# A change to a kernel

A Trainium2 kernel in raw Bass. Each change is traced through the code before it is run; then its result is given, and at the end why.

## The inputs

From the reference program:

~~~python
kernel_name = 'mk_perceiver_d1_seqx_r4_843d24'
~~~

The reference program's inputs, by name, type and shape:

~~~text
x: float32 [32, 64, 256]
ctx_768: float32 [32, 1601, 192]
L0_xattn_Wq: float32 [256, 1024]
L0_xattn_Wkv: float32 [192, 2048]
L0_xattn_Wproj: float32 [1024, 256]
L0_xattn_bproj: float32 [256]
L0_attn_W_in: float32 [1024, 256]
L0_attn_conv_w: float32 [512, 4]
L0_attn_conv_b: float32 [512]
L0_attn_W_xproj: float32 [33, 512]
L0_attn_A_log: float32 [16]
L0_attn_D_param: float32 [512]
L0_attn_W_out: float32 [256, 512]
L0_ffn_gW1: float32 [256, 256]
L0_ffn_gb1: float32 [256]
L0_ffn_gW2: float32 [8, 256]
L0_ffn_gb2: float32 [8]
L0_ffn_eW1: float32 [8, 1024, 256]
L0_ffn_eb1: float32 [8, 1024]
L0_ffn_eW2: float32 [8, 256, 1024]
L0_ffn_eb2: float32 [8, 256]
~~~

## The kernel

This version passes the check below. Parts that the changes do not touch are left out, as marked.

~~~python
from contextlib import ExitStack
import numpy as np
import concourse.bass as bass
from concourse import mybir
F32 = mybir.dt.float32
F16 = mybir.dt.float16
ALU = mybir.AluOpType
ACT = mybir.ActivationFunctionType
AX_X = mybir.AxisListType.X
P = 128
B, T, C = 32, 64, 256
J, CTX = 1601, 192
H, DK = 16, 64
HP = H // 2
PAIR_TOK = 2 * T
NPAIR = B // 2
JT = J // P
JR = J - JT * P
JN = JT + 1
C1 = CTX - P
SCALE = DK ** -0.5
EPS = 1e-5
DI, DS, DC = 512, 16, 4
# ... lines 24 to 28 left out
def bank(psum, i, n=512):
    return psum[:, 512 * i:512 * i + n]
class LayerNorm:
    def __init__(self, nc, ctx, tag, X, ident, psum, xT, nhalf, xn=None):
        def sb(name, shape):
            return ctx.enter_context(nc.sbuf_tensor(f"{tag}_{name}", shape, F32))
        def sem(name):
            return ctx.enter_context(nc.semaphore(f"{tag}_{name}"))
        self.X, self.ident, self.psum, self.xT, self.nhalf = X, ident, psum, xT, nhalf
        self.stats = sb("stats", [P, NPAIR, 6])
        self.diff = sb("diff", [P, NPAIR])
        self.var = sb("var", [P, NPAIR])
        self.mean = sb("mean", [P, NPAIR])
        self.rstd = sb("rstd", [P, NPAIR])
        self.xn = xn if xn is not None else sb("xn", [P, NPAIR, C])
        self.stats_done = sem("stats_done")
        self.var_done = sem("var_done")
        self.rstd_done = sem("rstd_done")
        self.wrapped = sem("wrapped")
        self.normed = sem("normed")
        self.turned = sem("turned")
        self.kept = sem("kept")
    def statistics(self, dve):
        st = self.stats
        with dve.Fori(0, NPAIR // 8) as i:
            for u in range(8):
                n = i * 8 + u
                dve.bn_stats(st[:, bass.ds(n, 1), :].rearrange("p a s -> p (a s)"),
                             self.X[:, bass.ds(n, 1), :].rearrange("p a c -> p (a c)")).then_inc(self.stats_done, 1)
        dve.wait_ge(self.stats_done, NPAIR)
        dve.tensor_tensor(self.diff[:, :], st[:, :, 1], st[:, :, 4], ALU.subtract).then_inc(self.stats_done, 1)
        dve.tensor_tensor(self.mean[:, :], st[:, :, 1], st[:, :, 4], ALU.add).then_inc(self.stats_done, 1)
        dve.tensor_tensor(self.var[:, :], st[:, :, 2], st[:, :, 5], ALU.add).then_inc(self.stats_done, 1)
        dve.wait_ge(self.stats_done, NPAIR + 1)
        dve.scalar_tensor_tensor(self.rstd[:, :], self.diff[:, :], 0.25, self.diff[:, :], ALU.mult,
                                 ALU.mult).then_inc(self.stats_done, 1)
        dve.wait_ge(self.stats_done, NPAIR + 4)
        dve.tensor_scalar(self.mean[:, :], self.mean[:, :], 0.5, None, ALU.mult).then_inc(self.stats_done, 1)
        dve.scalar_tensor_tensor(self.diff[:, :], self.var[:, :], 1.0 / C, self.rstd[:, :], ALU.mult,
                                 ALU.add).then_inc(self.stats_done, 1)
        dve.wait_ge(self.stats_done, NPAIR + 6)
        dve.tensor_scalar(self.var[:, :], self.diff[:, :], EPS, None, ALU.add).then_inc(self.var_done, 1)
    def vector(self, dve):
        self.statistics(dve)
        dve.wait_ge(self.rstd_done, 1)
        for n in range(NPAIR):
            dve.tensor_scalar(self.xn[:, n, :], self.X[:, n, :], self.mean[:, n:n + 1], self.rstd[:, n:n + 1],
                              ALU.subtract, ALU.mult).then_inc(self.normed, 1)
    def gpsimd(self, pool):
        pool.wait_ge(self.var_done, 1)
        pool.tensor_tensor(self.rstd[:, :], self.var[:, :], self.nhalf[:, :], ALU.pow).then_inc(self.rstd_done, 1)
    def turn(self, pe, g):
        pe.wait_ge(self.normed, 2 * g + 2)
        if g >= 4:
            pe.wait_ge(self.kept, g - 3)
# ... lines 84 to 87 left out
        ins.then_inc(self.turned, 1)
    def keep(self, act, g):
        act.wait_ge(self.turned, g + 1)
        act.activation(self.xT[:, :, 2 * g * P:(2 * g + 2) * P].rearrange("p k (n t) -> p k n t", n=2),
                       bank(self.psum, 4 + g % 4).rearrange("p (n k t) -> p k n t", n=2, k=2),
                       ACT.Copy).then_inc(self.kept, 1)
# ... lines 94 to 101 left out
        half = Q0[:, :, :, :].rearrange("p s b n -> p (s b n)")
# ... lines 103 to 128 left out
def build(nc, a, out):
    with ExitStack() as top:
        def sem(name):
            return top.enter_context(nc.semaphore(name))
        def tensor_in(ctx):
            def sb(name, shape, dt=F32):
                return ctx.enter_context(nc.sbuf_tensor(name, shape, dt))
            return sb
        sb = tensor_in(top)
        psum = top.enter_context(nc.psum_tensor("psum", [P, 8 * 512], F32))
        X = sb("X", [P, NPAIR, C])
        ident = sb("ident", [P, P])
        nhalf = sb("nhalf", [P, NPAIR])
        xT = sb("xT", [P, 2, B * T + 2 * PAIR_TOK])
        XS = nc.dram_tensor("x_rows", (B * T, C), F32, kind="Internal").ap()
        with ExitStack() as mid:
            Q0 = tensor_in(mid)("Q0", [P, 4, 2, H * T], F16)
            ss = StateSpaceWeights(Q0, sem)
            attention(nc, a, sem, tensor_in, psum, X, ident, nhalf, xT, Q0, ss)
            state_space(nc, a, sem, tensor_in, psum, X, ident, nhalf, xT, XS, ss)
        experts(nc, a, out, sem, tensor_in, psum, X, ident, nhalf, xT)
# ... lines 150 to 156 stand in the diff
        qT = sb("qT", [P, HP, 2, PAIR_TOK], F16)
        Q = [Q0, sb("Q1", [P, 4, 2, H * T], F16)]
        yN = [sb(f"yN{i}", [P, JN, 2 * CTX], F16) for i in range(2)]
        yT = [sb(f"yT{i}", [P, 3, J + 1], F16) for i in range(2)]
# ... lines 161 to 169 stand in the diff
        Oh = [sb(f"Oh{i}", [P, 3 * P], F16) for i in range(2)]
        OT = sb("OT", [P, HP, 2, 3, P], F16)
        R = [sb(f"R{i}", [P, 2, 4, PAIR_TOK], F16) for i in range(2)]
        mx = sb("mx", [P, 4])
        nb = sb("nb", [P, 2])
        den = sb("den", [P, 4])
        rden = sb("rden", [P, 4])
        bpr = sb("bpr", [P, C])
# ... lines 178 to 193 stand in the diff
        psM = bank(psum, 7)
        wk_flat = WkD[:, :, :, :, :].rearrange("p w g h n -> p w (g h n)")
        CUTS = HP // 2
        def fold_bank(n):
            return bank(psum, 4 + n % 3).rearrange("p (g c) -> p g c", c=C)
# ... lines 199 to 204 left out
        piece_cut = sem("piece_cut")
        pad_set = sem("halves_padded")
        scored = sem("scored")
        maxed = sem("maxed")
        biased = sem("biased")
        expd = sem("expd")
        recip = sem("recip")
        hi_kept = sem("hi_kept")
        lo_kept = sem("lo_kept")
        hi_turned = sem("hi_turned")
        lo_turned = sem("lo_turned")
        summed = sem("summed")
        olo_kept = sem("olo_kept")
        normed = sem("normed")
        o_hi = sem("o_hi")
        o_kept = sem("o_kept")
        o_turned = [sem(f"o_turned{i}") for i in range(2)]
        valued = sem("valued")
# ... lines 223 to 232 left out
        NT = 16 * NPAIR
        BEHIND = 2
        def place(G):
            p, t = divmod(G, 16)
            b, tt = divmod(t, HP)
# ... lines 238 to 246 left out
        def _(sp):
            def load(K):
                be, part = divmod(K, PIECES)
                s, done = stage[K % RING], loaded[K % RING]
                yt, yn = a["ctxT"][be], a["ctxN"][be]
                if K >= RING:
                    sp.wait_ge(piece_cut, K - RING + 1)
                if part < 2:
                    cols = half_cols(part)
                    sp.dma_start(s[:, 0:cols.stop - cols.start], yt[0:P, cols]).then_inc(done, 16)
                elif part < 4:
                    cols = half_cols(part)
                    sp.dma_start(s[0:C1, 0:cols.stop - cols.start], yt[P:CTX, cols]).then_inc(done, 16)
                    sp.dma_start(s[C1:P, 0:cols.stop - cols.start], yt[P:CTX, cols]).then_inc(done, 16)
                elif part < 7:
                    m = 4 * (part - 4)
# ... lines 263 to 275 stand in the diff
            sp.dma_start(Wpr, a["Wproj"].rearrange("(g p) n -> p g n", p=P)).then_inc(wpr_in, 16)
# ... lines 277 to 285 stand in the diff
                if p:
                    sp.wait_ge(valued, 2 * (p - 1) + tt // 4 + 1)
                sp.dma_start_transpose(OT[:, tt, b, :, :], Oh[G % 2][:, :]).then_inc(o_turned[G % 2], 16)
            for G in range(NT + BEHIND + 1):
                if G < NT:
# ... lines 291 to 302 stand in the diff
                    if G == B * PIECES - PIECES - 2:
                        sp.wait_ge(scored, 2 * 16 * (NPAIR - 1))
                    n = G - (B * PIECES - PIECES - 2)
# ... lines 306 to 308 left out
        def _(pool):
            def cut(K):
                be, part = divmod(K, PIECES)
                s, N_, T_ = stage[K % RING], yN[be % 2], yT[be % 2]
                if be == 1 and part == 4:
                    pool.wait_ge(wvp_done, CUTS)
                if be >= 2 and part == 0:
                    pool.wait_ge(scored, 2 * HP * (be - 1))
                if be >= 2 and part == 4:
                    pool.wait_ge(summed, HP * (be - 1))
                pool.wait_ge(loaded[K % RING], loaded_by(K))
                if part < 4:
                    cols = half_cols(part)
                    v = s[:, 0:cols.stop - cols.start]
                    if part < 2:
                        pool.tensor_copy(T_[:, 0, cols], v).then_inc(hi_cut, 1)
                        pool.wait_ge(hi_cut, K + 1)
                        pool.tensor_tensor(T_[:, 2, cols], v, T_[:, 0, cols], ALU.subtract).then_inc(piece_cut, 1)
# ... lines 327 to 333 stand in the diff
                    pool.tensor_copy(N_[0:r, m:m + w, 0:CTX], v).then_inc(hi_cut, 1)
# ... lines 335 to 342 stand in the diff
            for G in range(NT):
                p, t = divmod(G, 16)
                if t == 8:
                    if p == 0:
# ... lines 347 to 374 stand in the diff
                    for h2 in range(2):
                        for w in range(2):
                            ins = pe.matmul(ps[:, (2 * c + h2) * P:(2 * c + h2 + 1) * P],
                                            WkD[:, w, g, h2, c * P:(c + 1) * P], qT[:, g, h2, :],
                                            start=(w == 0), stop=(w == 1))
                ins.then_inc(qk_done, 1)
            def score(G):
                p, t, b, tt = place(G)
                if tt == 0:
                    pe.wait_ge(piece_cut, PIECES * (G // HP) + 4)
                if t == 0:
# ... lines 386 to 396 stand in the diff
                b = G // HP % 2
                if G % HP == 0:
                    pe.wait_ge(piece_cut, PIECES * (G // HP + 1))
                if G:
                    pe.wait_ge(normed, G)
                else:
                    pe.wait_ge(wvp_kept, 2 * CUTS)
                pe.wait_ge(hi_turned, 16 * (G + 1))
                pe.wait_ge(lo_turned, 16 * (G + 1))
                for n in range(JN):
                    k = P if n < JT else JR
                    pe.matmul(psO[:, 0:2 * CTX], hT[G % 2][0:k, n, :], yN[b][0:k, n, :], start=(n == 0), stop=False)
                    ins = pe.matmul(psO[:, 0:CTX], lT[G % 2][0:k, n, :], yN[b][0:k, n, 0:CTX], start=False, stop=(n == JN - 1))
                ins.then_inc(summed, 1)
            def values(n):
                p, half = divmod(n, 2)
                for i in range(2):
                    pe.wait_ge(o_turned[i], 8 * (16 * p + HP + 4 * half + 4))
                for j in range(4):
                    g = 4 * half + j
                    for i, (s, w, part) in enumerate([(0, 0, 0), (2, 0, 0), (0, 1, 0), (1, 0, 1), (1, 1, 1)]):
                        for h2 in range(2):
                            cols = slice(h2 * DK, h2 * DK + DK)
                            ins = pe.matmul(psM[cols, j * P:(j + 1) * P].rearrange("p (b t) -> p b t", b=2),
# ... lines 421 to 432 left out
            def turn_rows(g):
                pe.wait_ge(ln.normed, 2 * g + 2)
# ... lines 435 to 437 left out
                ins.then_inc(ln.turned, 1)
            def turn_next(g):
                pe.wait_ge(ln2.normed, 2 * g + 2)
                if g == 0:
                    pe.wait_ge(expd, NT)
                if g >= 4:
                    pe.wait_ge(ln2.kept, g - 3)
# ... lines 445 to 449 left out
                ins.then_inc(ln2.turned, 1)
            def fold(n):
# ... lines 452 to 457 left out
                for j in range(2):
# ... lines 459 to 461 left out
                    else:
                        for s in range(2):
                            pe.matmul(ps[:, j, 0:P], WvS[:, g, s, :], ident[:, :], start=(s == 0), stop=(s == 1))
                        for h2 in range(2):
                            cols = slice(h2 * DK, h2 * DK + DK)
                            for rows in (slice(0, C1), slice(C1, P)):
                                ins = pe.matmul(ps[rows, j, P + h2 * DK:P + h2 * DK + DK], WvS[:, g, 2, cols], ident[:, cols],
                                                start=True, stop=True)
# ... lines 470 to 478 stand in the diff
                if g in (0, 3):
                    pe.wait_ge(q_kept, g // 3 + 1)
                if g >= 4:
                    pe.wait_ge(qk_lo, g - 3)
                qk_group(g, bank(psum, (2 + g) % 4))
            for G in range(NT + BEHIND + 5):
                p, t = divmod(G, 16)
                if G < NT:
                    score(G)
                if BEHIND <= G < NT + BEHIND:
                    gather(G - BEHIND)
                for g in {NT + 1: range(4), NT + 3: range(4, 7), NT + 6: range(7, 8)}.get(G, ()):
# ... lines 491 to 496 left out
                if t == 4 and p:
                    if p + 1 < NPAIR:
                        pe.wait_ge(qk_lo, HP * (p + 1) + 2)
# ... lines 500 to 504 left out
                if t == 12 and p % 2 == 0 and p + 2 < NPAIR:
                    pe.wait_ge(qk_lo, HP * (p + 2))
                    turn_rows(p // 2 + 1)
                if t == 15 and G < NT:
# ... lines 509 to 515 stand in the diff
                if t in STEPS and p + 1 < NPAIR:
# ... lines 517 to 523 stand in the diff
                        pe.wait_ge(q_kept, 2 * p + 2 + i)
                    else:
                        pe.wait_ge(qk_lo, HP * (p + 1) + i - 2)
                        if t == 5 and p:
# ... lines 528 to 533 left out
        def _(act):
            def q_copy(n, ps=psM):
                half = n % 2
                act.wait_ge(q_done, n + 1)
                for h2 in range(2):
                    rows = slice(DK * h2, DK * h2 + DK)
                    ins = act.activation(qT[rows, 4 * half:4 * half + 4, h2, :], ps[rows, :].rearrange("p (g t) -> p g t", g=4),
                                         ACT.Copy)
                ins.then_inc(q_hi, 1)
            def qk_high(n, ps=psM):
                p, g = divmod(n, HP)
                act.wait_ge(qk_done, n + 1)
                for c in range(2):
                    ins = act.activation(Q[p % 2][:, c, :, 2 * g * T:(2 * g + 2) * T].rearrange("p b (h t) -> p h b t", h=2),
                                         ps[:, 2 * c * P:(2 * c + 2) * P].rearrange("p (h b t) -> p h b t", h=2, b=2),
                                         ACT.Copy)
# ... lines 550 to 558 stand in the diff
                act.wait_ge(recip, G + 1)
                act.activation(Olo[:, :], psO[:, CTX:2 * CTX], ACT.Copy, scale=rden[:, G % 4:G % 4 + 1]).then_inc(olo_kept, 1)
            def o_high(G):
                act.wait_ge(normed, G + 1)
                if G >= 2:
                    act.wait_ge(o_turned[G % 2], 16 * (G // 2))
                act.activation(Oh[G % 2][:, 0:CTX], psT[:, 0:CTX], ACT.Copy).then_inc(o_hi, 1)
            def r_high(n):
                act.wait_ge(valued, n + 1)
                if n >= 2:
                    act.wait_ge(projected, n - 1)
                act.activation(R[n % 2][:, 0, :, :], psM.rearrange("p (g t) -> p g t", g=4), ACT.Copy).then_inc(r_hi, 1)
            def keep_next(g):
# ... lines 572 to 589 stand in the diff
                qk_high(g, bank(psum, (2 + g) % 4))
            for G in range(NT + BEHIND + 5):
                p, t = divmod(G, 16)
                if G < NT:
                    exponentials(G)
                if BEHIND + 1 <= G < NT + BEHIND + 1:
                    o_high(G - BEHIND - 1)
                for g in {NT + 2: range(4), NT + 3: range(4, 7), NT + 6: range(7, 8)}.get(G, ()):
                    keep_next(g)
                if BEHIND <= G < NT + BEHIND:
                    sum_low(G - BEHIND)
                if G < 2:
                    for n in range(CUTS * G, CUTS * G + CUTS):
# ... lines 603 to 608 stand in the diff
                    r_high(2 * p)
                if t in STEPS and p + 1 < NPAIR:
                    i = STEPS.index(t)
                    if i < 2:
                        q_copy(2 * p + 2 + i)
                    else:
                        qk_high(HP * (p + 1) + i - 2)
        @block.vector
        def _(dve):
            def q_low(n, ps=psM):
                half = n % 2
                dve.wait_ge(q_hi, n + 1)
                for h2 in range(2):
                    rows, other = slice(DK * h2, DK * h2 + DK), slice(DK - DK * h2, P - DK * h2)
                    ins = dve.tensor_tensor(qT[other, 4 * half:4 * half + 4, h2, :], ps[rows, :].rearrange("p (g t) -> p g t", g=4),
                                            qT[rows, 4 * half:4 * half + 4, h2, :], ALU.subtract)
                ins.then_inc(q_kept, 1)
            def qk_low(n, ps=psM):
                p, g = divmod(n, HP)
                dve.wait_ge(qk_hi, n + 1)
                for c in range(2):
                    hi, lo = (Q[p % 2][:, s, :, 2 * g * T:(2 * g + 2) * T].rearrange("p b (h t) -> p h b t", h=2)
                              for s in (c, 2 + c))
                    ins = dve.tensor_tensor(lo, ps[:, 2 * c * P:(2 * c + 2) * P].rearrange("p (h b t) -> p h b t", h=2, b=2),
                                            hi, ALU.subtract)
# ... lines 634 to 640 stand in the diff
                dve.tensor_scalar(nb[:, G % 2:G % 2 + 1], mx[:, m:m + 1], mx[:, m + 1:m + 2], -SCALE,
# ... lines 642 to 650 stand in the diff
            def normalise(G):
                dve.wait_ge(olo_kept, G + 1)
                if G:
                    dve.wait_ge(o_kept, G)
                dve.scalar_tensor_tensor(psT[:, 0:CTX], psO[:, 0:CTX], rden[:, G % 4:G % 4 + 1], Olo[:, :], ALU.mult,
                                         ALU.add).then_inc(normed, 1)
            def o_low(G):
                o = Oh[G % 2]
                dve.wait_ge(o_hi, G + 1)
                dve.tensor_tensor(o[:, CTX:2 * P], psT[:, P:CTX], o[:, P:CTX], ALU.subtract)
                dve.tensor_tensor(o[:, 2 * P:], psT[:, 0:P], o[:, 0:P], ALU.subtract).then_inc(o_kept, 1)
            def r_low(n):
                dve.wait_ge(r_hi, n + 1)
                dve.tensor_tensor(R[n % 2][:, 1, :, :], psM.rearrange("p (g t) -> p g t", g=4), R[n % 2][:, 0, :, :],
                                  ALU.subtract).then_inc(r_kept, 1)
# ... lines 666 to 694 stand in the diff
                w = slice(512 * g, 512 * g + 512)
                dve.wait_ge(wk_hi, g // 4 + 1)
                dve.tensor_tensor(wk_flat[:, 1, w], Wk32[:, w], wk_flat[:, 0, w], ALU.subtract).then_inc(wk_lo, 1)
            def fold_low(n):
# ... lines 699 to 711 stand in the diff
            for g in range(HP):
                qk_low(g, bank(psum, (2 + g) % 4))
            for G in range(NT + BEHIND + 5):
# ... lines 715 to 720 stand in the diff
                    o_low(G - BEHIND - 1)
                if G == NT + 1:
                    dve.wait_ge(ln2.rstd_done, 1)
                    dve.wait_ge(lo_kept, NT)
                    dve.wait_ge(scored, 2 * NT)
                    dve.wait_ge(summed, NT - 1)
                    next_rows(range(8))
                if G == NT + 3:
                    next_rows(range(8, NPAIR - 1))
                if BEHIND <= G < NT + BEHIND:
                    normalise(G - BEHIND)
                if G < 2:
                    for n in range(CUTS * G, CUTS * G + CUTS):
# ... lines 734 to 743 stand in the diff
                        q_low(2 * p + 2 + i)
                    else:
                        qk_low(HP * (p + 1) + i - 2)
                if t == 6 and p:
                    dve.wait_ge(projected, 2 * p)
                    dve.wait_ge(x_biased, p)
# ... lines 750 to 760 stand in the diff
    x_by_step = sem("x_by_step")
    x_stored = sem("x_stored")
    Dp, eA, ss_in = ss.Dp, ss.eA, ss.loaded
    GB = P // DS
    NG = B // GB
# ... lines 766 to 769 left out
    with ExitStack() as ctx:
        sb = tensor_in(ctx)
        xD = sb("xD", [P, KD, B * T])
# ... lines 773 to 783 left out
        with ExitStack() as cs:
# ... lines 785 to 809 left out
            PARTS = (slice(0, NG - 1), slice(NG - 1, NG))
            pad_set = sem("pad_set")
            block = cs.enter_context(nc.Block())
            @block.sync
            def _(sp):
                sp.dma_start(XS.rearrange("(n p) c -> p n c", p=P), X[:, :, :]).then_inc(x_stored, 16)
                by_batch = a["sel"].rearrange("(h t b) s m -> h b t s m", h=2, b=GB)
                for h in range(2):
                    for b in range(GB):
                        lo = 64 * h + 8 * b
                        sp.dma_start(sel[lo:lo + 8, :, :], by_batch[h, b]).then_inc(sel_in, 16)
                sp.wait_ge(x_stored, 16)
                rows = XS.rearrange("(b q j) c -> j b q c", q=T // 4, j=4)
                for j in range(4):
                    sp.dma_start(X[32 * j:32 * j + 32, :, :], rows[j]).then_inc(x_by_step, 16)
            def low(engine, g, tiles):
# ... lines 826 to 832 left out
            def _(pe):
# ... lines 834 to 866 left out
                def spread_dbl(part):
                    gs = PARTS[part]
                    for q in range(3):
                        for b in range(GB):
                            lo = (GB - 1 - b) * DS
# ... lines 872 to 898 left out
            def _(act):
                act.wait_ge(ss_in, 128)
                act.wait_ge(pad_set, 1)
# ... lines 902 to 913 left out
                def dt_exponential(part):
                    cols = slice(PARTS[part].start * T, PARTS[part].stop * T)
                    act.wait_ge(dt_step, 16 * part + 1)
                    act.activation(w[1][:, cols], w[0][:, cols], ACT.Exp).then_inc(dt_exp, 1)
                def decays(part):
                    gs = PARTS[part]
                    act.wait_ge(dt_step, 16 * part + 16)
                    act.activation(dec[:, gs, :].rearrange("p g t -> p (g t)"), w[4][:, gs.start * T:gs.stop * T], ACT.Exp,
                                   scale=-1.0).then_inc(dt_exp, 1)
# ... lines 923 to 968 left out
            def _(dve):
# ... lines 970 to 975 left out
                def small_low(g):
                    dve.wait_ge(xd_hi, g + 1)
                    hi, lo = (xd[:, h, g, :, :].rearrange("p b t -> p (b t)") for h in range(2))
# ... lines 979 to 1049 left out
        h2 = [sb(f"h2_{g}", [P, DI]) for g in range(NG)]
# ... lines 1051 to 1080 left out
        def _(dve):
# ... lines 1082 to 1093 left out
            def add(p):
# ... lines 1095 to 1117 left out
        def _(act):
# ... lines 1119 to 1123 left out
            for t in range(T):
                for g in range(NG):
                    act.wait_ge(clipped, NG * t + g + 1)
                    act.activation(h1[g][:, :], hs[g][(t + 1) % 2][:, :], ACT.Copy,
                                   scale=dec[:, g, t:t + 1]).then_inc(h1_done, 1)
# ... lines 1129 to 1205 left out
def experts(nc, a, out, sem, tensor_in, psum, X, ident, nhalf, xT):
    NQ = T // 4
    with ExitStack() as ctx:
        sb = tensor_in(ctx)
# ... lines 1210 to 1216 left out
        hT = sb("hT", [P, B * T])
# ... lines 1218 to 1257 left out
        def cut(pool, st, j):
# ... lines 1259 to 1262 left out
            hi, lo = (v[st % 2][:, 4 * j:4 * j + 4, :].rearrange("p (k u) n -> p k (u n)", k=2) for v in (whi, wlo))
# ... lines 1264 to 1280 left out
        with ExitStack() as cs:
# ... lines 1282 to 1288 left out
            xn = W1[0][:, :, :].rearrange("p t n -> p (t n)")[:, 0:NPAIR * C].rearrange("p (n c) -> p n c", c=C)
# ... lines 1290 to 1294 left out
            ln = LayerNorm(nc, cs, "ln3", X, ident, psum, xT, nhalf, xn)
# ... lines 1296 to 1409 left out
        def mixed_out(st, u):
            s, cols = st % 4, slice(16 * u, 16 * u + 16)
# ... lines 1412 to 1435 left out
        def _(pe):
# ... lines 1437 to 1477 left out
            def apply2(ob, q):
                Q, r = divmod(q, 2)
# ... lines 1480 to 1549 left out
        def _(dve):
# ... lines 1551 to 1553 left out
            def add(ob, Q):
# ... lines 1555 to 1559 left out
            def gate_rows(q):
                rows = slice(32 * q, 32 * q + 32)
# ... lines 1562 to 1574 left out
def kernel(**inputs):
# ... lines 1576 to 1581 left out
    WkS = np.zeros((2, DK, HP, 2, 2 * P), np.float32)
    WvS = np.zeros((2, DK, HP, 3, P), np.float32)
    for h2 in range(2):
# ... lines 1585 to 1623 left out
~~~

## The check

Each version is built for the chip and then run in the instruction-level simulator with its race detector on. The run must end, and the outputs must be finite and agree with the reference within bounds. A version can fail by a data race, a semaphore race, a deadlock, NaN or inf, wrong values, a read of memory that it has not written, or a refusal by the build. The simulator fills memory that was never written with NaN and refuses most reads of bytes that still belong to an earlier tile. The race detector takes semaphore waits and drains, with what follows from them, as order. Queue order serves between TensorE's matmuls and transposes, except in the row-tile case below; on another engine it does not order a compute instruction's write after an earlier compute instruction's read, whatever the distance. It also counts as data races, when nothing orders them, two engines on one PSUM bank and 32-partition quadrant, reads included; two matmuls from different row tiles of one tiling mode into one bank and quadrant; and two Pool instructions in which different Q7 cores both read or both write the same 16 partitions, the cores being counted from each operand's start partition. A wait on an engine's compute instruction covers its earlier compute instructions. Most reads of SBUF or PSUM bytes last written under another tensor's name are refused, padding included.

## Change 1, to the kernel above

~~~diff
--- before.py
+++ after.py
@@ -150,7 +150,8 @@
 def attention(nc, a, sem, tensor_in, psum, X, ident, nhalf, xT, Q0, ss):
     with ExitStack() as ctx:
         sb = tensor_in(ctx)
-        Wq = sb("Wq", [P, 2, H * DK])
+        Wq16 = sb("Wq16", [P, 2, 2, H * DK], F16)
+        xh = sb("xh", [P, 2, 2, 2 * PAIR_TOK], F16)
         WkD = sb("WkD", [P, 2, HP, 2, 2 * P], F16)
         Wv16 = sb("Wv16", [P, 2, HP, 2, P], F16)
         Wp16 = sb("Wp16", [P, 2, HP, C], F16)
@@ -161,9 +162,11 @@
         JH = 801
         PIECES, RING = 8, 3
         stage = [sb(f"stage{i}", [P, JH]) for i in range(RING)]
-        prob = sb("prob", [P, J])
-        ph = sb("ph", [P, JN * P], F16)
-        pl = sb("pl", [P, JN * P], F16)
+        xT_flat = xT[:, :, :].rearrange("p k t -> p (k t)")
+        halves = xT_flat[:, B * T + 2 * PAIR_TOK:].bitcast(F16)
+        prob = [xT_flat[:, 0:J], sb("prob", [P, J])[:, :]]
+        ph = [halves[:, 0:JN * P], sb("ph", [P, JN * P], F16)[:, :]]
+        pl = [halves[:, JN * P:2 * JN * P], sb("pl", [P, JN * P], F16)[:, :]]
         hT = [sb(f"hT{i}", [P, JN, P], F16) for i in range(2)]
         lT = [sb(f"lT{i}", [P, JN, P], F16) for i in range(2)]
         Olo = sb("Olo", [P, CTX])
@@ -178,16 +181,22 @@
         Wk32 = Q[1][:, :, :, :].rearrange("p s b n -> p (s b n)").bitcast(F32)
         WvS = Wk32[:, 0:HP * 3 * P].rearrange("p (g s n) -> p g s n", g=HP, s=3)
         Wpr = yN[1][:, :, :].rearrange("p n c -> p (n c)")[:, 0:2 * HP * C].bitcast(F32).rearrange("p (g c) -> p g c", g=HP)
+        Wq32 = OT[:, :, :, :, :].rearrange("p g b s n -> p (g b s n)").bitcast(F32)[:, 0:2 * H * DK].rearrange("p (k n) -> p k n", k=2)
         xn = xT[:, :, B * T:]
         ln = LayerNorm(nc, ctx, "ln1", X, ident, psum, xT, nhalf, xn)
+        shift = sb("shift", [P, NPAIR])
+        shifted = sem("shifted")
         ln2 = LayerNorm(nc, ctx, "ln2", X, ident, psum, xT, nhalf, xn)
         XN2 = [v.bitcast(F32)[:, 0:9 * C].rearrange("p (n c) -> p n c", c=C)
                for v in (yN[0][:, :, :].rearrange("p n c -> p (n c)"), yT[0][:, :, :].rearrange("p s j -> p (s j)"))]
-        x_in, w_in, wk_in, bias_in = sem("x_in"), sem("w_in"), sem("wk_in"), sem("bias_in")
+        x_in, x_rest, w_in, wk_in, bias_in = sem("x_in"), sem("x_rest"), sem("w_in"), [sem("wk_in0"), sem("wk_in1")], sem("bias_in")
+        wq_hi, wq_lo, rows_hi, rows_kept = sem("wq_hi"), sem("wq_lo"), sem("rows_hi"), sem("rows_kept")
         half_set, wk_hi, wk_lo, x_biased = sem("half_set"), sem("wk_hi"), sem("wk_lo"), sem("x_biased")
         wpr_in, wvs_in = sem("wpr_in"), sem("wvs_in")
         wvp_done, wvp_hi, wvp_kept = sem("wvp_done"), sem("wvp_hi"), sem("wvp_kept")
-        psS = psum[:, 0:2048]
+        SB = 223
+        psS = psum[:, SB:SB + J]
+        CHUNKS = [(max(0, 512 * c - SB), min(J, 512 * (c + 1) - SB)) for c in range(4)]
         psP = bank(psum, 4, C)
         psT = bank(psum, 5)
         psO = bank(psum, 6)
@@ -263,13 +272,15 @@
                     sp.dma_start(s[:, 0:4 * CTX].rearrange("p (m c) -> p m c", c=CTX), yn[:, m:m + 4, :]).then_inc(done, 16)
                 else:
                     sp.dma_start(s[0:JR, 0:CTX], a["ctxR"][be]).then_inc(done, 16)
-            sp.dma_start(X[:, :, :], a["x"].rearrange("(n p) c -> p n c", p=P)).then_inc(x_in, 16)
+            rows = a["x"].rearrange("(n p) c -> p n c", p=P)
+            sp.dma_start(X[:, 0:2, :], rows[:, 0:2, :]).then_inc(x_in, 16)
+            sp.dma_start(Wq32, a["Wq"].rearrange("(k p) n -> p k n", p=P)).then_inc(w_in, 16)
             sp.dma_start(ident[:, :], a["ident"]).then_inc(x_in, 16)
             Wk4 = Wk32.rearrange("p (g h n) -> p g h n", g=HP, h=2)
-            for h2 in range(2):
-                for rows in (slice(0, DK), slice(DK, P)):
-                    sp.dma_start(Wk4[rows, :, h2, :], a["WkS"][h2 * DK:(h2 + 1) * DK, :, h2, :]).then_inc(wk_in, 16)
-            sp.dma_start(Wq[:, :, :], a["Wq"].rearrange("(k p) n -> p k n", p=P)).then_inc(w_in, 16)
+            for g in (0, 4):
+                for h2 in range(2):
+                    for half in (slice(0, DK), slice(DK, P)):
+                        sp.dma_start(Wk4[half, g:g + 4, h2, :], a["WkS"][h2 * DK:(h2 + 1) * DK, g:g + 4, h2, :]).then_inc(wk_in[g // 4], 16)
             for K in range(RING):
                 load(K)
             sp.dma_start(bpr[:, :], a["bproj"].partition_broadcast(P)).then_inc(bias_in, 16)
@@ -277,9 +288,10 @@
             load(RING)
             sp.wait_ge(wk_lo, HP)
             sp.dma_start(WvS, a["WvS"]).then_inc(wvs_in, 16)
+            sp.dma_start(X[:, 2:, :], rows[:, 2:, :]).then_inc(x_rest, 16)
             for K in range(RING + 1, PIECES + 2):
                 load(K)
-            sp.wait_ge(pad_set, 2)
+            sp.wait_ge(pad_set, 4)
             def turn_o(G):
                 p, t, b, tt = place(G)
                 sp.wait_ge(o_kept, G + 1)
@@ -291,12 +303,12 @@
                     if G >= 2:
                         sp.wait_ge(summed, G - 1)
                     sp.wait_ge(hi_kept, G + 1)
-                    sp.dma_start_transpose(hT[G % 2][:, :, :], ph[:, :]).then_inc(hi_turned, 16)
+                    sp.dma_start_transpose(hT[G % 2][:, :, :], ph[G % 2]).then_inc(hi_turned, 16)
                 if G > BEHIND:
                     turn_o(G - BEHIND - 1)
                 if G < NT:
                     sp.wait_ge(lo_kept, G + 1)
-                    sp.dma_start_transpose(lT[G % 2][:, :, :], pl[:, :]).then_inc(lo_turned, 16)
+                    sp.dma_start_transpose(lT[G % 2][:, :, :], pl[G % 2]).then_inc(lo_turned, 16)
                 if G + PIECES + 2 < B * PIECES:
                     load(G + PIECES + 2)
                 elif G < NT - 4:
@@ -327,7 +339,10 @@
                     else:
                         pool.tensor_copy(T_[:, 1, cols], v).then_inc(hi_cut, 1)
                         pool.wait_ge(hi_cut, K + 1)
-                        pool.tensor_tensor(T_[0:C1, 1, cols], v[0:C1, :], T_[0:C1, 1, cols], ALU.subtract).then_inc(piece_cut, 1)
+                        low = slice(C1, P) if part == 2 else slice(0, C1)
+                        pool.tensor_tensor(T_[low, 1, cols], v[low, :], T_[low, 1, cols], ALU.subtract).then_inc(piece_cut, 1)
+                        if part == 2:
+                            pool.wait_ge(piece_cut, K + 1)
                 else:
                     m, w, r = 4 * (part - 4), (4, 4, 4, 1)[part - 4], JR if part == 7 else P
                     v = s[0:r, 0:w * CTX].rearrange("p (m c) -> p m c", c=CTX)
@@ -335,8 +350,10 @@
                     pool.wait_ge(hi_cut, K + 1)
                     pool.tensor_tensor(N_[0:r, m:m + w, CTX:], v, N_[0:r, m:m + w, 0:CTX], ALU.subtract).then_inc(piece_cut, 1)
             pool.wait_ge(half_set, 1)
-            ln.gpsimd(pool)
-            pool.wait_ge(wk_lo, HP)
+            def factor(norm, n, cols):
+                pool.wait_ge(norm.var_done, n)
+                pool.tensor_tensor(norm.rstd[:, cols], norm.var[:, cols], nhalf[:, cols], ALU.pow).then_inc(norm.rstd_done, 1)
+            factor(ln, 1, slice(0, 2))
             for K in range(PIECES):
                 cut(K)
             cut(PIECES)
@@ -347,28 +364,26 @@
                         pool.wait_ge(bias_in, 16)
                     pool.wait_ge(ln.normed, 2 * (p // 2) + 2)
                     pool.tensor_tensor(X[:, p, :], X[:, p, :], bpr[:, :], ALU.add).then_inc(x_biased, 1)
+                if G == 7:
+                    factor(ln, 2, slice(2, NPAIR))
                 if G == NT - 6:
-                    pool.wait_ge(ln2.var_done, 1)
-                    pool.tensor_tensor(ln2.rstd[:, 0:NPAIR - 1], ln2.var[:, 0:NPAIR - 1], nhalf[:, 0:NPAIR - 1],
-                                       ALU.pow).then_inc(ln2.rstd_done, 1)
+                    factor(ln2, 1, slice(0, NPAIR - 1))
                 pool.wait_ge(hi_kept, G + 1)
-                if G:
-                    pool.wait_ge(lo_turned, 16 * G)
-                pool.tensor_tensor(pl[:, 0:J], prob[:, :], ph[:, 0:J], ALU.subtract).then_inc(lo_kept, 1)
+                if G >= 2:
+                    pool.wait_ge(lo_turned, 16 * (G - 1))
+                pool.tensor_tensor(pl[G % 2][:, 0:J], prob[G % 2], ph[G % 2][:, 0:J], ALU.subtract).then_inc(lo_kept, 1)
                 if G + PIECES + 1 < B * PIECES:
                     cut(G + PIECES + 1)
-            pool.wait_ge(ln2.var_done, 2)
-            pool.tensor_tensor(ln2.rstd[:, NPAIR - 1:], ln2.var[:, NPAIR - 1:], nhalf[:, NPAIR - 1:],
-                               ALU.pow).then_inc(ln2.rstd_done, 1)
+            factor(ln2, 2, slice(NPAIR - 1, NPAIR))
         @block.tensor
         def _(pe):
             def q_half(pair, half, ps=psM):
                 for g in range(4):
-                    for k in range(2):
+                    for n, (w, x, k) in enumerate([(0, 0, 0), (0, 0, 1), (0, 1, 0), (0, 1, 1), (1, 0, 0), (1, 0, 1)]):
                         ins = pe.matmul(ps[:, g * P:(g + 1) * P],
-                                        Wq[:, k, (4 * half + g) * P:(4 * half + g + 1) * P],
-                                        xT[:, k, pair * PAIR_TOK:(pair + 1) * PAIR_TOK],
-                                        start=(k == 0), stop=(k == 1))
+                                        Wq16[:, w, k, (4 * half + g) * P:(4 * half + g + 1) * P],
+                                        xh[:, x, k, pair % 2 * PAIR_TOK:(pair % 2 + 1) * PAIR_TOK],
+                                        start=(n == 0), stop=(n == 5))
                 ins.then_inc(q_done, 1)
             def qk_group(g, ps=psM):
                 for c in range(2):
@@ -386,11 +401,16 @@
                     pe.wait_ge(qk_lo, HP * (p + 1))
                 if G:
                     pe.wait_ge(expd, G)
+                for c in (0, 3, 1, 2):
+                    lo, hi = CHUNKS[c]
+                    rows = slice(0, C1) if c < 2 else slice(C1, P)
+                    pe.matmul(psS[:, lo:hi], Q[p % 2][rows, 3, b, tt * P:(tt + 1) * P], yT[b][rows, 1, lo:hi],
+                              start=True, stop=False)
                 for c in range(4):
-                    lo, hi = 512 * c, min(J, 512 * (c + 1))
-                    for n, (q, y) in enumerate([(0, 0), (1, 1), (0, 2), (2, 0), (3, 1)]):
+                    lo, hi = CHUNKS[c]
+                    for n, (q, y) in enumerate([(0, 0), (1, 1), (0, 2), (2, 0)]):
                         ins = pe.matmul(psS[:, lo:hi], Q[p % 2][:, q, b, tt * P:(tt + 1) * P],
-                                        yT[b][:, y, lo:hi], start=(n == 0), stop=(n == 4))
+                                        yT[b][:, y, lo:hi], start=False, stop=(n == 3))
                     if c in (1, 3):
                         ins.then_inc(scored, 1)
             def gather(G):
@@ -470,9 +490,9 @@
                 ins.then_inc(wvp_done, 1)
             pe.wait_ge(x_in, 32)
             turn_rows(0)
-            pe.wait_ge(ln.kept, 1)
-            pe.wait_ge(w_in, 16)
+            pe.wait_ge(rows_kept, 1)
             for half in range(2):
+                pe.wait_ge(wq_lo, half + 1)
                 q_half(0, half, bank(psum, half))
             for g in range(HP):
                 pe.wait_ge(wk_lo, g + 1)
@@ -509,7 +529,7 @@
                     if p + 1 < NPAIR:
                         pe.wait_ge(qk_lo, HP * (p + 2))
                         if p % 2 == 0 and p + 2 < NPAIR:
-                            pe.wait_ge(ln.kept, p // 2 + 2)
+                            pe.wait_ge(rows_kept, p // 2 + 2)
                     else:
                         pe.wait_ge(r_kept, 2 * p)
                     values(2 * p)
@@ -517,7 +537,7 @@
                     i = STEPS.index(t)
                     if i == 0:
                         pe.wait_ge(qk_lo, HP * (p + 1))
-                        pe.wait_ge(ln.kept, (p + 1) // 2 + 1)
+                        pe.wait_ge(rows_kept, (p + 1) // 2 + 1)
                         if p:
                             pe.wait_ge(r_kept, 2 * p - 1)
                     elif i < 3:
@@ -550,9 +570,9 @@
                 ins.then_inc(qk_hi, 1)
             def exponentials(G):
                 act.wait_ge(biased, G + 1)
-                if G:
-                    act.wait_ge(lo_kept, G)
-                act.activation(prob[:, :], psS[:, 0:J], ACT.Exp, bias=nb[:, G % 2:G % 2 + 1], scale=SCALE,
+                if G >= 2:
+                    act.wait_ge(lo_kept, G - 1)
+                act.activation(prob[G % 2], psS, ACT.Exp, bias=nb[:, G % 2:G % 2 + 1], scale=SCALE,
                                accum_out=den[:, G % 4:G % 4 + 1]).then_inc(expd, 1)
             def sum_low(G):
                 act.wait_ge(summed, G + 1)
@@ -572,18 +592,31 @@
                 act.wait_ge(ln2.turned, g + 1)
                 act.activation(xT[:, :, 2 * g * P:(2 * g + 2) * P].rearrange("p k (n t) -> p k n t", n=2),
                                bank(psum, g % 4).rearrange("p (n k t) -> p k n t", n=2, k=2), ACT.Copy).then_inc(ln2.kept, 1)
+            def normal_rows(g):
+                act.wait_ge(shifted, 1)
+                act.wait_ge(ln.turned, g)
+                for n in range(2):
+                    pair = 2 * g + n
+                    act.activation(xn[:, n, :], X[:, pair, :], ACT.Identity, bias=shift[:, pair:pair + 1],
+                                   scale=ln.rstd[:, pair:pair + 1]).then_inc(ln.normed, 1)
             def keep_rows(g):
                 act.wait_ge(ln.turned, g + 1)
-                act.activation(xT[:, :, 2 * g * P:(2 * g + 2) * P].rearrange("p k (n t) -> p k n t", n=2),
-                               psM.rearrange("p (n k t) -> p k n t", n=2, k=2), ACT.Copy).then_inc(ln.kept, 1)
+                act.activation(xh[:, 0, :, :].rearrange("p k (n t) -> p k n t", n=2),
+                               psM.rearrange("p (n k t) -> p k n t", n=2, k=2), ACT.Copy).then_inc(rows_hi, 1)
             def fold_high(n):
                 act.wait_ge(wvp_done, n + 1)
                 act.activation(folded(0, n), fold_bank(n), ACT.Copy).then_inc(wvp_hi, 1)
-            act.wait_ge(wk_in, 64)
+            act.wait_ge(w_in, 16)
             for half in range(2):
+                w = slice(512 * half, 512 * half + 512)
+                act.activation(Wq16[:, 0, :, w], Wq32[:, :, w], ACT.Copy).then_inc(wq_hi, 1)
+            def wk_high(half):
                 w = slice(2048 * half, 2048 * half + 2048)
+                act.wait_ge(wk_in[half], 64)
                 act.activation(wk_flat[:, 0, w], Wk32[:, w], ACT.Copy).then_inc(wk_hi, 1)
+            wk_high(0)
             keep_rows(0)
+            wk_high(1)
             for half in range(2):
                 q_copy(half, bank(psum, half))
             for g in range(HP):
@@ -603,6 +636,8 @@
                         fold_high(n)
                 if t == 4 and p:
                     r_high(2 * p - 1)
+                if t == 11 and p % 2 == 0 and p + 2 < NPAIR:
+                    normal_rows(p // 2 + 1)
                 if t == 12 and p % 2 == 0 and p + 2 < NPAIR:
                     keep_rows(p // 2 + 1)
                 if t == 15 and G < NT:
@@ -634,7 +669,7 @@
                 ins.then_inc(qk_lo, 1)
             def maximum(G):
                 m = 2 * (G % 2)
-                for n, (lo, hi) in enumerate([(0, 1024), (1024, J)]):
+                for n, (lo, hi) in enumerate([(0, JH), (JH, J)]):
                     dve.wait_ge(scored, 2 * G + n + 1)
                     dve.tensor_reduce(mx[:, m + n:m + n + 1], psS[:, lo:hi], AX_X, ALU.max).then_inc(maxed, 1)
                 dve.wait_ge(maxed, 2 * G + 2)
@@ -642,9 +677,9 @@
                                   ALU.max, ALU.mult).then_inc(biased, 1)
             def high(G):
                 dve.wait_ge(expd, G + 1)
-                if G:
-                    dve.wait_ge(hi_turned, 16 * G)
-                dve.tensor_copy(ph[:, 0:J], prob[:, :]).then_inc(hi_kept, 1)
+                if G >= 2:
+                    dve.wait_ge(hi_turned, 16 * (G - 1))
+                dve.tensor_copy(ph[G % 2][:, 0:J], prob[G % 2]).then_inc(hi_kept, 1)
             def reciprocal(G):
                 dve.wait_ge(expd, G + 1)
                 dve.reciprocal(rden[:, G % 4:G % 4 + 1], den[:, G % 4:G % 4 + 1]).then_inc(recip, 1)
@@ -666,29 +701,44 @@
             def next_stats(pair):
                 dve.wait_ge(x_added, pair + 1)
                 dve.bn_stats(ln2.stats[:, pair, :], X[:, pair, :]).then_inc(ln2.stats_done, 1)
-            def next_factors(cols, done):
-                st = ln2.stats
-                diff, var, mean, rstd = (v[:, cols] for v in (ln2.diff, ln2.var, ln2.mean, ln2.rstd))
-                dve.wait_ge(ln2.stats_done, done)
-                dve.tensor_tensor(diff, st[:, cols, 1], st[:, cols, 4], ALU.subtract).then_inc(ln2.stats_done, 1)
-                dve.tensor_tensor(mean, st[:, cols, 1], st[:, cols, 4], ALU.add).then_inc(ln2.stats_done, 1)
-                dve.tensor_tensor(var, st[:, cols, 2], st[:, cols, 5], ALU.add).then_inc(ln2.stats_done, 1)
-                dve.wait_ge(ln2.stats_done, done + 1)
-                dve.scalar_tensor_tensor(rstd, diff, 0.25, diff, ALU.mult, ALU.mult).then_inc(ln2.stats_done, 1)
-                dve.wait_ge(ln2.stats_done, done + 4)
-                dve.tensor_scalar(mean, mean, 0.5, None, ALU.mult).then_inc(ln2.stats_done, 1)
-                dve.scalar_tensor_tensor(diff, var, 1.0 / C, rstd, ALU.mult, ALU.add).then_inc(ln2.stats_done, 1)
-                dve.wait_ge(ln2.stats_done, done + 6)
-                dve.tensor_scalar(var, diff, EPS, None, ALU.add).then_inc(ln2.var_done, 1)
+            def factors(norm, cols, done):
+                st = norm.stats
+                diff, var, mean, rstd = (v[:, cols] for v in (norm.diff, norm.var, norm.mean, norm.rstd))
+                dve.wait_ge(norm.stats_done, done)
+                dve.tensor_tensor(diff, st[:, cols, 1], st[:, cols, 4], ALU.subtract).then_inc(norm.stats_done, 1)
+                dve.tensor_tensor(mean, st[:, cols, 1], st[:, cols, 4], ALU.add).then_inc(norm.stats_done, 1)
+                dve.tensor_tensor(var, st[:, cols, 2], st[:, cols, 5], ALU.add).then_inc(norm.stats_done, 1)
+                dve.wait_ge(norm.stats_done, done + 1)
+                dve.scalar_tensor_tensor(rstd, diff, 0.25, diff, ALU.mult, ALU.mult).then_inc(norm.stats_done, 1)
+                dve.wait_ge(norm.stats_done, done + 4)
+                dve.tensor_scalar(mean, mean, 0.5, None, ALU.mult).then_inc(norm.stats_done, 1)
+                dve.scalar_tensor_tensor(diff, var, 1.0 / C, rstd, ALU.mult, ALU.add).then_inc(norm.stats_done, 1)
+                dve.wait_ge(norm.stats_done, done + 6)
+                dve.tensor_scalar(var, diff, EPS, None, ALU.add).then_inc(norm.var_done, 1)
             def next_rows(pairs):
                 for pair in pairs:
                     dve.tensor_scalar(XN2[pair // 9][:, pair % 9, :], X[:, pair, :], ln2.mean[:, pair:pair + 1],
                                       ln2.rstd[:, pair:pair + 1], ALU.subtract, ALU.mult).then_inc(ln2.normed, 1)
-            def normal_rows(g):
-                if g:
-                    dve.wait_ge(ln.turned, g)
+            def row_stats(pairs):
+                for pair in pairs:
+                    dve.bn_stats(ln.stats[:, pair, :], X[:, pair, :]).then_inc(ln.stats_done, 1)
+            def rows_low(g):
+                dve.wait_ge(rows_hi, g + 1)
+                hi, lo = (xh[:, h, :, :].rearrange("p k (n t) -> p k n t", n=2) for h in range(2))
+                dve.tensor_tensor(lo, psM.rearrange("p (n k t) -> p k n t", n=2, k=2), hi, ALU.subtract).then_inc(rows_kept, 1)
+            def wq_low(half):
+                w = slice(512 * half, 512 * half + 512)
+                dve.wait_ge(wq_hi, half + 1)
+                dve.tensor_tensor(Wq16[:, 1, :, w], Wq32[:, :, w], Wq16[:, 0, :, w], ALU.subtract).then_inc(wq_lo, 1)
+            def row_shifts():
+                dve.wait_ge(ln.rstd_done, 2)
+                cols = slice(2, NPAIR)
+                dve.scalar_tensor_tensor(shift[:, cols], ln.mean[:, cols], -1.0, ln.rstd[:, cols], ALU.mult,
+                                         ALU.mult).then_inc(shifted, 1)
+            def first_rows():
+                dve.wait_ge(ln.rstd_done, 1)
                 for n in range(2):
-                    pair = 2 * g + n
+                    pair = n
                     dve.tensor_scalar(xn[:, n, :], X[:, pair, :], ln.mean[:, pair:pair + 1], ln.rstd[:, pair:pair + 1],
                                       ALU.subtract, ALU.mult).then_inc(ln.normed, 1)
             def wk_low(g):
@@ -699,13 +749,19 @@
                 dve.wait_ge(wvp_hi, n + 1)
                 dve.tensor_tensor(folded(1, n), fold_bank(n), folded(0, n), ALU.subtract).then_inc(wvp_kept, 1)
             dve.memset(nhalf[:, :], -0.5).then_inc(half_set, 1)
-            dve.memset(ph[:, J:], 0.0).then_inc(pad_set, 1)
-            dve.memset(pl[:, J:], 0.0).then_inc(pad_set, 1)
+            for v in ph + pl:
+                dve.memset(v[:, J:], 0.0).then_inc(pad_set, 1)
             dve.wait_ge(x_in, 32)
-            ln.statistics(dve)
-            dve.wait_ge(ln.rstd_done, 1)
-            normal_rows(0)
-            for g in range(HP):
+            row_stats(range(2))
+            factors(ln, slice(0, 2), 2)
+            wq_low(0)
+            first_rows()
+            wq_low(1)
+            for g in range(4):
+                wk_low(g)
+                if g == 0:
+                    rows_low(0)
+            for g in range(4, HP):
                 wk_low(g)
             q_low(0, bank(psum, 0))
             q_low(1, bank(psum, 1))
@@ -715,6 +771,12 @@
                 p, t = divmod(G, 16)
                 if G < NT:
                     maximum(G)
+                    if G == 6:
+                        factors(ln, slice(2, NPAIR), NPAIR + 6)
+                    if G == 8:
+                        row_shifts()
+                    if G == NT - 8:
+                        factors(ln2, slice(0, NPAIR - 1), NPAIR - 1)
                     high(G)
                     reciprocal(G)
                 if BEHIND + 1 <= G < NT + BEHIND + 1:
@@ -734,10 +796,14 @@
                         fold_low(n)
                 if t == 4 and p:
                     r_low(2 * p - 1)
-                if t == 11 and p % 2 == 0 and p + 2 < NPAIR:
-                    normal_rows(p // 2 + 1)
+                if t == 12 and p % 2 == 0 and p + 2 < NPAIR:
+                    rows_low(p // 2 + 1)
                 if t == 15 and G < NT:
                     r_low(2 * p)
+                if 2 <= G < 6:
+                    if G == 2:
+                        dve.wait_ge(x_rest, 16)
+                    row_stats(range(4 * G - 6, min(4 * G - 2, NPAIR)))
                 if t in STEPS and p + 1 < NPAIR:
                     i = STEPS.index(t)
                     if i < 2:
@@ -750,11 +816,9 @@
                     dve.tensor_tensor(X[:, p - 1, :], psP, X[:, p - 1, :], ALU.add).then_inc(x_added, 1)
                 if t == 7 and 0 < p < NPAIR:
                     next_stats(p - 1)
-                if G == NT - 8:
-                    next_factors(slice(0, NPAIR - 1), NPAIR - 1)
                 if G == NT + 6:
                     next_stats(NPAIR - 1)
-                    next_factors(slice(NPAIR - 1, NPAIR), NPAIR + 6)
+                    factors(ln2, slice(NPAIR - 1, NPAIR), NPAIR + 6)
                     dve.wait_ge(ln2.rstd_done, 2)
                     next_rows(range(NPAIR - 1, NPAIR))
 def state_space(nc, a, sem, tensor_in, psum, X, ident, nhalf, xT, XS, ss):
~~~

### Trace

1. Hunks in order.
- Wq becomes fp16 `Wq16` (high, low), and `xh` holds fp16 row pairs.
- `prob`, `ph`, `pl` become pairs; slot 0 lies in `xT`.
- `Wq32` is a view of OT. `shift` and the semaphores `x_rest`, `wk_in[2]`, `wq_hi/lo`, `rows_hi/kept`, `shifted` are new.
- psS starts at PSUM column 223, cut into CHUNKS.
- SP splits the X and Wk loads and transposes `ph[G % 2]`, `pl[G % 2]`; `pad_set` is awaited at 4.
- Pool puts the low part in rows 64-127 for part 2, drops a `wk_lo` wait, and relaxes `lo_turned`.
- PE runs six-product q and half-row score matmuls.
- ACT takes over `normal_rows`. DVE staggers the statistics and relaxes `hi_turned`.

2. Space, in bytes per partition. X 16384, ident 512, nhalf 64, xT 18432, Q0 16384: 51776. Wq16 8192, xh 2048, WkD 16384, Wv16 8192, Wp16 8192, qT 4096, Q1 16384: 115264. yN 19968, yT 19224, stage 9612: 164068. prob[1] 6404, ph[1] and pl[1] 6656, hT and lT 13312: 190440. Olo 768, Oh 1536, OT 12288, R 4096: 209128. bpr 1024, small ones 56, two norms and shift 1344: 211552. The limit is about 208 KiB. The printed tensors fit, with about 1.2 KiB for padding.

3. Do the `xT` views overlap? A row of xT is 2304 words. `prob[0]` is words 0-1600. xn is 2048-2303 and 4352-4607. `ph[0]` and `pl[0]` take 3328 halves, words 2304-3967. They are disjoint. At the end `keep_next` writes over them; it follows `ln2.normed`, and DVE waited for `lo_kept, NT` and `summed, NT - 1` first. The latter includes gather(NT-2), which awaited both transposes of slot 0. That order holds.

4. Wq32 needs 2048 words and OT has 3072. ACT and DVE read it before the first `turn_o`, which waits for `o_kept`, a later DVE increment, and DVE had awaited `wq_hi`. All writes and reads use OT's name.

5. Chunks are 0-289, 289-801, 801-1313, 1313-1601, at PSUM columns 223-512, 512-1024, 1024-1536, 1536-1824. None crosses a bank, and `maximum` splits at 801, the boundary between banks 1 and 2. Half-row matmuls use rows 0-63 into banks 0 and 1, rows 64-127 into banks 2 and 3, so two row tiles never share a bank. Each bank's `start=True` comes first, and four full-row products then accumulate.

6. Is the fp16 high part where Q[3] reads it? `low` is rows 64-127 for part 2, leaving high values in rows 0-63; part 3 is the reverse. The body of `half_cols` is not printed, but with JH = 801 the column split matches the chunk split. On Pool, the part 2 subtraction starts at partition 64, so cores 0-3 serve partitions that cores 4-7 serve in the full-height copy. `hi_cut, K + 1` orders it before, and `piece_cut, K + 1` orders part 3 after. Both gaps are closed.

7. Statistics counts: `row_stats(range(2))` gives 2, six increments make 8, fourteen more at G = 2..5 make 22 = `NPAIR + 6`. The second `factors` then gives `var_done` 2, and Pool at G = 7 gives `rstd_done` 2. `row_shifts` runs at G = 8, before `normal_rows(1)` at t = 11, which waits for `shifted`. The value is x*rstd - mean*rstd, the same normalisation.

8. Start-up: each `wk_in[i]` gets four DMAs, 64. DVE runs wq_low(0), first_rows, wq_low(1), wk_low(0), rows_low(0). ACT runs both Wq copies, wk_high(0), keep_rows(0), wk_high(1). PE awaits `rows_kept, 1`, then `wq_lo`. No cycle appears. `xh` is rewritten only after `ln.turned`, which PE raises after waiting for `qk_lo, HP * (p + 2)`, hence after both q products. Bank 7 is read by ACT then DVE through `rows_hi`, and PE returns after `rows_kept`.

9. The removed `wk_lo, HP` wait on Pool: cuts of batch element 0 write yN[0] and yT[0], not Q[1] or yN[1], where weights lie. Batch element 1 part 4 keeps `wvp_done`. Nothing printed needed it.

10. Slots of `prob`: exp(G) waits for `lo_kept, G - 1`, so Pool's read at G-2 is done, and DVE's before it through `hi_kept`.

11. Transposes: what separates two that increment `hi_turned`? Formerly high(G) waited for 16 * G, so transpose G-1 had landed before `hi_kept` reached G + 1, and SP issued transpose G only after that. One was in flight at a time. Now the wait is `hi_turned, 16 * (G - 1)` and only for G >= 2.

12. First trips. high(0) and high(1) wait for no transpose. SP issues hi transpose 0 after `hi_kept, 1`. It then awaits `lo_kept, 1`, which Pool raises from `hi_kept` alone, issues lo transpose 0, and calls a load that awaits only `piece_cut`. At G = 1 there is no `summed` wait; SP awaits `hi_kept, 2` and issues hi transpose 1. Nothing has waited for transpose 0.

13. gather(0) waits for `hi_turned, 16`, as does high(2). Both transposes may be in flight, each giving 16 in parts, so 16 can be, say, 9 from the first and 7 from the second. The Trainium skill's DMA page says completion is not FIFO per issuing engine, and that two DMAs in flight on one semaphore let a wait pass before the earlier has landed. Queue order on SP closes nothing.

14. Middle trip, G = 10. Before hi transpose 10, SP waits for `summed, 9`, so gather(8) is done, which awaited 16 * 9, transposes 0-8. high(10) awaited 16 * 9 too. Transpose 9 may be open. gather(9) waits for 160, which increments of transpose 10 can help meet. Does another path order them? score(10) precedes gather(8) on PE, and `turn_o(7)` at trip 10 comes after the transpose, so no. At G = NT-1 the same holds.

15. `lo_turned` is alike: Pool at G = 1 has no wait, then lo transposes 0 and 1 can overlap, while Pool at G = 2 and gather(0) await 16. By contrast `o_turned` has two semaphores by parity, and `loaded` one per ring slot; these two kept one each.

16. Weighing: space, aliases, chunks, counts and start-up hold. The unordered increments on `hi_turned` and `lo_turned` exist from the first trips on every schedule as a missing order. A data race on hT or ph would follow from the same gap, but the ambiguous wait is the direct fault. The forecast is a semaphore race at the first waits for 16.

Verdict before the run: it fails with a semaphore race (chance of passing: 8 in 100).

### Result

The version failed with a semaphore race.

~~~text
SemaphoreRace: PE (I-4926) waits for semaphore $148 hi_turned >= 16, which can be met by SP (I-89) (incremented it to 16) and also by SP (I-96) (incremented it to 32): on hardware the wait may pass after either.
~~~

## Trying a fix

Steps 11 to 15 found this: I-89 and I-96 are SP's first two hi transposes, both feeding hi_turned, on which PE's gather(0) waits for 16. A repair can count overlapping transposes apart. One semaphore per slot parity does so and keeps the overlap; lo_turned needs the same.

~~~diff
--- before.py
+++ after.py
@@ -221,6 +221,6 @@
         hi_kept = sem("hi_kept")
         lo_kept = sem("lo_kept")
-        hi_turned = sem("hi_turned")
-        lo_turned = sem("lo_turned")
+        hi_turned = [sem(f"hi_turned{i}") for i in range(2)]
+        lo_turned = [sem(f"lo_turned{i}") for i in range(2)]
         summed = sem("summed")
         olo_kept = sem("olo_kept")
@@ -304,10 +304,10 @@
                         sp.wait_ge(summed, G - 1)
                     sp.wait_ge(hi_kept, G + 1)
-                    sp.dma_start_transpose(hT[G % 2][:, :, :], ph[G % 2]).then_inc(hi_turned, 16)
+                    sp.dma_start_transpose(hT[G % 2][:, :, :], ph[G % 2]).then_inc(hi_turned[G % 2], 16)
                 if G > BEHIND:
                     turn_o(G - BEHIND - 1)
                 if G < NT:
                     sp.wait_ge(lo_kept, G + 1)
-                    sp.dma_start_transpose(lT[G % 2][:, :, :], pl[G % 2]).then_inc(lo_turned, 16)
+                    sp.dma_start_transpose(lT[G % 2][:, :, :], pl[G % 2]).then_inc(lo_turned[G % 2], 16)
                 if G + PIECES + 2 < B * PIECES:
                     load(G + PIECES + 2)
@@ -371,5 +371,5 @@
                 pool.wait_ge(hi_kept, G + 1)
                 if G >= 2:
-                    pool.wait_ge(lo_turned, 16 * (G - 1))
+                    pool.wait_ge(lo_turned[G % 2], 16 * (G // 2))
                 pool.tensor_tensor(pl[G % 2][:, 0:J], prob[G % 2], ph[G % 2][:, 0:J], ALU.subtract).then_inc(lo_kept, 1)
                 if G + PIECES + 1 < B * PIECES:
@@ -422,6 +422,6 @@
                 else:
                     pe.wait_ge(wvp_kept, 2 * CUTS)
-                pe.wait_ge(hi_turned, 16 * (G + 1))
-                pe.wait_ge(lo_turned, 16 * (G + 1))
+                pe.wait_ge(hi_turned[G % 2], 16 * (G // 2 + 1))
+                pe.wait_ge(lo_turned[G % 2], 16 * (G // 2 + 1))
                 for n in range(JN):
                     k = P if n < JT else JR
@@ -679,5 +679,5 @@
                 dve.wait_ge(expd, G + 1)
                 if G >= 2:
-                    dve.wait_ge(hi_turned, 16 * (G - 1))
+                    dve.wait_ge(hi_turned[G % 2], 16 * (G // 2))
                 dve.tensor_copy(ph[G % 2][:, 0:J], prob[G % 2]).then_inc(hi_kept, 1)
             def reciprocal(G):
~~~

Transpose G is issued after hi_kept or lo_kept reaches G + 1, and high(G) or Pool has by then awaited transpose G-2 with 16 * (G // 2) on the same semaphore. So each semaphore has one transpose open at a time, and gather(G) counts exactly its own. Two more semaphores are used; no space is. The risk left is a use of either name on a left-out line, or another fault that the first one hid. Chance of passing: 85 in 100.

The patched version passed the check.

The run confirms that the parity semaphores remove the reported race, and no further fault shows under the check; the patched version was not run on a chip. The patch cures the fault. It gives up no overlap and no part of the change, and costs two more semaphores. The `lo_turned` half is mended in the same patch and was not tested alone. No other printed place shows the same slip.

## Why change 1 failed

The deciding rule is in the Trainium skill's DMA page: two DMAs in flight on one semaphore can fill each other's count, so each in-flight slot needs its own. Before the change, `dve.wait_ge(hi_turned, 16 * G)` in `high(G)` and the like wait on `lo_turned` in Pool kept one transpose open per semaphore. By that page a chip can read a stale `hT`, so it is at risk too; not run.

The trace in hindsight. The forecast before the first run was right, by the true cause, which steps 11 to 13 reached. Recounted: 211552 bytes, chunk edges 289, 801 and 1313, 22 statistics increments, and 144 against 160 at trip 10 all hold.

The order that step 3 claims does hold, but the wait it names does not prove it in the failing version: `gather(NT - 2)` awaits 16 * 255 on the shared semaphores, which transpose NT - 1 can help meet. What proves it is on ACT: `sum_low(NT - 1)` waits for `summed, NT` one trip before the first `keep_next`, and `gather(NT - 1)` awaits 16 * 256, which needs every transpose. Step 14 has the same slip: the 16 * 9 that `gather(8)` awaits does not prove transposes 0-8 landed, since transpose 9 can help meet it. The patched version gives these waits their meaning.

Step 6 rested partly on the left-out body of `half_cols`. That the patched version passes with only these semaphores and their waits altered settles, for the check, the doubts on aliases, row tiles, space and start-up.

To carry over. When a change relaxes a wait that kept DMAs apart, as double-buffering their source does, check whether two of them can now be in flight on one semaphore while a wait counts only the earlier. The Trainium skill asks for one semaphore per in-flight slot. Sharing one is sound where the wait counts all the increments in flight, as `pe.wait_ge(x_in, 32)` does for two DMAs, or where each increment it does not count is ordered after the wait or after the increments it counts.
